# A change to a kernel

A Trainium2 kernel in Tile for eight cores. Each change is traced through the code before it is run; then its result is given, and at the end why.

## The inputs

From the reference program:

~~~python
kernel_name = 'mk_adaln_d1_jaxref_r4_b4c9d0'
~~~

The reference program's inputs, by name, type and shape, before any split over the cores:

~~~text
L0_attn_x: bfloat16 [1, 4096, 256]
L0_attn_Wq: bfloat16 [256, 256]
L0_attn_bq: bfloat16 [256]
L0_attn_Wk: bfloat16 [256, 256]
L0_attn_bk: bfloat16 [256]
L0_attn_Wv: bfloat16 [256, 256]
L0_attn_bv: bfloat16 [256]
L0_attn_Wo: bfloat16 [256, 256]
L0_attn_bo: bfloat16 [256]
L0_ffn_gate_w: bfloat16 [256, 8]
L0_ffn_gate_b: bfloat16 [8]
L0_ffn_W1: bfloat16 [8, 256, 1024]
L0_ffn_b1: bfloat16 [8, 1024]
L0_ffn_W2: bfloat16 [8, 1024, 256]
L0_ffn_b2: bfloat16 [8, 256]
L0_c: bfloat16 [1, 256]
L0_wmod: bfloat16 [256, 1536]
~~~

## The kernel

This version passes the check below.

~~~python
import concourse.bass as bass
import concourse.tile as tile
from concourse import mybir
from concourse.kernels.custom_comms.mesh import (
    tile_mesh_allgather_device,
    tile_mesh_alltoall_device,
)
from concourse.masks import make_identity
F32 = mybir.dt.float32
BF = mybir.dt.bfloat16
OP = mybir.AluOpType
AF = mybir.ActivationFunctionType
GROUPS = [list(range(8))]
ALL = ("core_a", "core_b", "hbm")
S, D, HD = 4096, 256, 16
NB = 8
E, FF = 8, 1024
SHIFT = 0.25
def input_shard_spec():
    return {
        "L0_attn_Wq": (None, ALL),
        "L0_attn_Wk": (None, ALL),
        "L0_attn_Wv": (None, ALL),
        "L0_attn_bq": (ALL,),
        "L0_attn_bk": (ALL,),
    }
def kernel(tc: tile.TileContext, ins: dict, outs: list) -> None:
    nc = tc.nc
    x = ins["L0_attn_x"]
    out = outs[0]
    pid = nc.sync.partition_id()
    from contextlib import ExitStack
    with ExitStack() as es:
        cst = es.enter_context(tc.sbuf_pool(name="cst", bufs=1))
        wrk = es.enter_context(tc.sbuf_pool(name="wrk", bufs=2))
        ppool = es.enter_context(tc.sbuf_pool(name="ppool", bufs=4))
        post = es.enter_context(tc.sbuf_pool(name="post", bufs=2))
        ps_s = es.enter_context(tc.psum_pool(name="ps_s", bufs=2))
        ps_o = es.enter_context(tc.psum_pool(name="ps_o", bufs=1))
        ps_m = es.enter_context(tc.psum_pool(name="ps_m", bufs=2))
        ps_y = es.enter_context(tc.psum_pool(name="ps_y", bufs=1))
        xt = []
        for b in range(NB):
            t = cst.tile([128, 4, D], BF, name=f"xt{b}")
            nc.sync.dma_start(out=t[:], in_=x[0, b * 512:(b + 1) * 512, :].rearrange("(t p) d -> p t d", p=128))
            xt.append(t)
            if b == 0:
                c_col = cst.tile([128, 2], BF, name="c_col")
                nc.scalar.dma_start(out=c_col[:], in_=ins["L0_c"][0, :].rearrange("(k p) -> p k", p=128))
                wmod = cst.tile([128, 2, 1536], BF, name="wmod")
                nc.scalar.dma_start(out=wmod[:], in_=ins["L0_wmod"].rearrange("(k p) n -> p k n", p=128))
                wqkv = cst.tile([128, 3, 2, 32], BF, name="wqkv")
                for i, n in enumerate(("Wq", "Wk", "Wv")):
                    nc.gpsimd.dma_start(out=wqkv[:, i], in_=ins["L0_attn_" + n].rearrange("(k p) n -> p k n", p=128))
                bq_col = cst.tile([128, 1], BF, name="bq_col")
                bk_col = cst.tile([128, 1], BF, name="bk_col")
                for t_, n in ((bq_col, "bq"), (bk_col, "bk")):
                    for g in range(4):
                        for s in range(2):
                            h = g % 2
                            nc.gpsimd.dma_start(
                                out=t_[32 * g + 16 * s:32 * g + 16 * s + 16, :],
                                in_=ins["L0_attn_" + n][16 * h:16 * h + 16].rearrange("(p o) -> p o", o=1))
        wo = cst.tile([128, 2, D], BF, name="wo")
        nc.scalar.dma_start(out=wo[:], in_=ins["L0_attn_Wo"].rearrange("(k p) n -> p k n", p=128))
        bv_col = cst.tile([128, 2], BF, name="bv_col")
        nc.scalar.dma_start(out=bv_col[:], in_=ins["L0_attn_bv"].rearrange("(k p) -> p k", p=128))
        bo_bc = cst.tile([128, D], BF, name="bo_bc")
        nc.scalar.dma_start(out=bo_bc[:], in_=ins["L0_attn_bo"].rearrange("(o n) -> o n", o=1).to_broadcast([128, D]))
        gw = cst.tile([128, 2, E], BF, name="gw")
        nc.scalar.dma_start(out=gw[:], in_=ins["L0_ffn_gate_w"].rearrange("(k p) n -> p k n", p=128))
        gb_bc = cst.tile([128, E], BF, name="gb_bc")
        nc.scalar.dma_start(out=gb_bc[:], in_=ins["L0_ffn_gate_b"].rearrange("(o n) -> o n", o=1).to_broadcast([128, E]))
        b1r = cst.tile([64, 128], BF, name="b1r")
        nc.scalar.dma_start(out=b1r[:], in_=ins["L0_ffn_b1"].rearrange("e (f p) -> (e f) p", p=128))
        b2 = cst.tile([E, D], BF, name="b2")
        nc.scalar.dma_start(out=b2[:], in_=ins["L0_ffn_b2"][:, :])
        xown = cst.tile([128, 4, D], BF, name="xown")
        for j in range(4):
            nc.sync.dma_start(out=xown[:, j], in_=x[0, bass.ds(pid * 128 + j * 1024, 128), :])
        w1, w2 = [], []
        for e in range(E):
            a = cst.tile([128, 2, FF], BF, name=f"w1_{e}")
            nc.sync.dma_start(out=a[:], in_=ins["L0_ffn_W1"][e].rearrange("(k p) n -> p k n", p=128))
            w1.append(a)
            a = cst.tile([128, 8, D], BF, name=f"w2_{e}")
            nc.sync.dma_start(out=a[:], in_=ins["L0_ffn_W2"][e].rearrange("(f p) n -> p f n", p=128))
            w2.append(a)
        ident = cst.tile([128, 128], BF, name="ident")
        make_identity(nc, ident[:])
        zeros = cst.tile([128, 512], BF, name="zeros")
        nc.vector.memset(zeros[:], 0.0)
        mhalf = cst.tile([128, 4], F32, name="mhalf")
        nc.gpsimd.memset(mhalf[:], -0.5)
        rid = cst.tile([128, 1], mybir.dt.int32, name="rid")
        nc.gpsimd.iota(rid[:], pattern=[[0, 1]], base=0, channel_multiplier=1)
        rb = cst.tile([128, 1], mybir.dt.int32, name="rb")
        nc.vector.tensor_scalar(rb[:], rid[:], 16, None, OP.bitwise_and)
        notind = cst.tile([128, 1], F32, name="notind")
        nc.vector.tensor_scalar(notind[:], rb[:], 1.0 / 16.0, None, OP.mult)
        ind = cst.tile([128, 1], F32, name="ind")
        nc.vector.tensor_scalar(ind[:], notind[:], -1.0, 1.0, OP.mult, OP.add)
        bq = cst.tile([128, 1], F32, name="bq")
        nc.vector.tensor_copy(bq[:], bq_col[:])
        tb = cst.tile([128, 1], F32, name="tb")
        nc.vector.scalar_tensor_tensor(tb[:], bq[:], notind[:], ind[:], OP.mult, OP.add)
        kb = cst.tile([128, 1], F32, name="kb")
        nc.vector.tensor_tensor(kb[:], bk_col[:], ind[:], OP.mult)
        kb2 = cst.tile([128, 1], F32, name="kb2")
        nc.vector.scalar_tensor_tensor(kb2[:], notind[:], -SHIFT, kb[:], OP.mult, OP.add)
        wqd = cst.tile([128, 2, 4, 2, 16], BF, name="wqd")
        wkd = cst.tile([128, 2, 4, 2, 16], BF, name="wkd")
        nc.vector.memset(wkd[:], 0.0)
        for k in range(2):
            for g in range(2):
                sq = wqkv[:, 0, k, :].rearrange("p (h i) -> p h i", h=2)
                sk = wqkv[:, 1, k, :].rearrange("p (h i) -> p h i", h=2)
                for s in range(2):
                    nc.gpsimd.tensor_copy(wqd[:, k, 2 * g:2 * g + 2, s, :], sq)
                nc.gpsimd.tensor_copy(wkd[:, k, 2 * g:2 * g + 2, 0, :], sk)
        vaug = cst.tile([128, 32, 2, 17], BF, name="vaug")
        nc.gpsimd.memset(vaug[:, :, :, 16:17], 1.0)
        th = cst.tile([128, 2], F32, name="th")
        nc.scalar.activation(th[:], c_col[:], AF.Tanh, scale=0.5)
        sg = cst.tile([128, 2], F32, name="sg")
        nc.vector.tensor_scalar(sg[:], th[:], 0.5, 0.5, OP.mult, OP.add)
        sc_c = cst.tile([128, 2], BF, name="sc_c")
        nc.vector.tensor_tensor(sc_c[:], sg[:], c_col[:], OP.mult)
        sc_b = cst.tile([128, 2, 128], BF, name="sc_b")
        nc.vector.tensor_copy(sc_b[:], sc_c[:].unsqueeze(2).to_broadcast([128, 2, 128]))
        mps = ps_m.tile([128, 512], F32, name="mm", tag="mm")
        for vi, v in enumerate((0, 1, 3, 4)):
            for ch in range(2):
                col = 2 * vi + ch
                for k in range(2):
                    nc.tensor.matmul(mps[:, col:col + 1], wmod[:, k, 256 * v + 128 * ch:256 * v + 128 * ch + 128],
                                     sc_c[:, k:k + 1], start=(k == 0), stop=(k == 1))
        mcol = cst.tile([128, 4, 2], F32, name="mcol")
        nc.vector.tensor_copy(mcol[:].rearrange("p a b -> p (a b)"), mps[:, 0:8])
        for vi in (1, 3):
            nc.vector.tensor_scalar(mcol[:, vi], mcol[:, vi], 1.0, None, OP.add)
        sa, ca, sb, cb = (mcol[:, i] for i in range(4))
        gates = []
        def post_setup():
            for gi, v in enumerate((2, 5)):
                gps = ps_m.tile([128, 512], F32, name="mm", tag="mm")
                for k in range(2):
                    nc.tensor.matmul(gps[:, 0:D], sc_b[:, k, :], wmod[:, k, 256 * v:256 * v + 256],
                                     start=(k == 0), stop=(k == 1))
                graw = cst.tile([128, D], F32, name=f"graw{gi}")
                nc.vector.tensor_copy(graw[:], gps[:, 0:D])
                sgn = cst.tile([128, D], F32, name=f"sgn{gi}")
                nc.vector.tensor_scalar(sgn[:], graw[:], 0.0, 2.0, OP.is_ge, OP.mult)
                nc.vector.tensor_scalar(sgn[:], sgn[:], -1.0, None, OP.add)
                nc.vector.tensor_tensor(graw[:], graw[:], sgn[:], OP.mult)
                g_ = cst.tile([128, D], F32, name=f"g{gi}")
                nc.vector.scalar_tensor_tensor(g_[:], graw[:], 0.25, sgn[:], OP.max, OP.mult)
                gates.append(g_)
            ga = gates[0]
            bvb = cst.tile([128, 2, 128], BF, name="bvb")
            nc.vector.tensor_copy(bvb[:], bv_col[:].unsqueeze(2).to_broadcast([128, 2, 128]))
            bps = ps_m.tile([128, 512], F32, name="mm", tag="mm")
            for k in range(2):
                nc.tensor.matmul(bps[:, 0:D], bvb[:, k, :], wo[:, k, :], start=(k == 0), stop=(k == 1))
            boe = cst.tile([128, D], F32, name="boe")
            nc.vector.tensor_tensor(boe[:], bps[:, 0:D], bo_bc[:], OP.add)
            nc.vector.tensor_tensor(boe[:], boe[:], ga[:], OP.mult)
            wog = cst.tile([128, 2, D], BF, name="wog")
            for k in range(2):
                nc.vector.tensor_tensor(wog[:, k], wo[:, k], ga[:], OP.mult)
            xr = cst.tile([128, 4, D], F32, name="xr")
            for j in range(4):
                nc.gpsimd.tensor_tensor(xr[:, j], xown[:, j], boe[:], OP.add)
            b1ps = ps_m.tile([128, 64], BF, name="mm", tag="mm")
            nc.tensor.transpose(b1ps[:], b1r[:], ident[0:64, 0:64])
            b1c = cst.tile([128, 64], F32, name="b1c")
            nc.vector.tensor_copy(b1c[:], b1ps[:])
            return wog, xr, b1c
        hT = cst.tile([128, 2, S], BF, name="hT")
        QT, KT = [], []
        def qkv(b):
            mv = wrk.tile([128, 4, 2], F32, name="mv")
            for t in range(4):
                st = wrk.tile([128, 6], F32, name="st", bufs=4)
                nc.vector.bn_stats(st[:], xt[b][:, t, :])
                nc.vector.bn_aggr(mv[:, t, :], st[:])
            ve = wrk.tile([128, 4], F32, name="ve")
            nc.gpsimd.tensor_scalar(ve[:], mv[:, :, 1], 1.0, 1e-5, OP.mult, OP.add)
            rs = wrk.tile([128, 4], F32, name="rs")
            nc.gpsimd.tensor_tensor(rs[:], ve[:], mhalf[:], OP.pow)
            tp = ps_m.tile([128, 2, 4, 128], BF, name="tp", tag="mm")
            for t in range(4):
                hh = wrk.tile([128, D], BF, name="hh", bufs=4)
                nc.vector.tensor_scalar(hh[:], xt[b][:, t, :], mv[:, t, 0:1], rs[:, t:t + 1], OP.subtract, OP.mult)
                for k in range(2):
                    nc.tensor.transpose(tp[:, k, t, :], hh[:, 128 * k:128 * k + 128], ident[:])
            sl = slice(512 * b, 512 * b + 512)
            for k in range(2):
                nc.vector.tensor_scalar(hT[:, k, sl], tp[:, k].rearrange("p a b -> p (a b)"),
                                        ca[:, k:k + 1], sa[:, k:k + 1], OP.mult, OP.add)
            qp = ps_m.tile([128, 512], F32, name="mm", tag="mm")
            for k in range(2):
                nc.tensor.matmul(qp[:], wqd[:, k].rearrange("p a b c -> p (a b c)"), hT[:, k, sl], start=(k == 0), stop=(k == 1))
            qt_ = wrk.tile([128, 512], F32, name="qt_")
            nc.vector.tensor_scalar(qt_[:], qp[:], notind[:], tb[:], OP.mult, OP.add)
            q_ = cst.tile([128, 512], BF, name=f"QT{b}")
            nc.vector.scalar_tensor_tensor(q_[:], qp[:], bq[:], qt_[:], OP.add, OP.mult)
            QT.append(q_)
            kp = ps_m.tile([128, 512], F32, name="mm", tag="mm")
            for k in range(2):
                nc.tensor.matmul(kp[:], wkd[:, k].rearrange("p a b c -> p (a b c)"), hT[:, k, sl], start=(k == 0), stop=(k == 1))
            k_ = cst.tile([128, 512], BF, name=f"KT{b}")
            nc.vector.tensor_scalar(k_[:], kp[:], kb2[:], None, OP.add)
            KT.append(k_)
            vp = ps_m.tile([128, 4, 32], F32, name="vp", tag="mm")
            for t in range(4):
                for k in range(2):
                    nc.tensor.matmul(vp[:, t, :], hT[:, k, 512 * b + 128 * t:512 * b + 128 * t + 128], wqkv[:, 2, k, :],
                                     start=(k == 0), stop=(k == 1))
            nc.vector.tensor_copy(vaug[:, 4 * b:4 * b + 4, :, 0:16], vp[:].rearrange("p t (h i) -> p t h i", h=2))
        den = cst.tile([128, NB, 8], F32, name="den")
        def attention(b, send):
            o = ps_o.tile([128, 4, 2, 17], F32, name="o")
            nc.tensor.matmul(o[:].rearrange("p a b c -> p (a b c)"), zeros[:, 0:128], zeros[:, 0:136],
                             start=True, stop=False, skip_group_check=True)
            def kslice(g, j):
                return KT[j // 4][32 * g:32 * g + 32, 128 * (j % 4):128 * (j % 4) + 128]
            def run(width, segs):
                sp = ps_s.tile([128, 2, 512], F32, name="sp")
                for h in range(2):
                    for si, (c0, j, q0, nq, _) in enumerate(segs):
                        g = h + 2 * (segs[0][1] % 2)
                        nc.tensor.matmul(sp[:, h, c0:c0 + 128 * nq], kslice(g, j),
                                         QT[b][32 * g:32 * g + 32, 128 * q0:128 * (q0 + nq)],
                                         start=True, stop=True)
                p = ppool.tile([128, 2, 512], BF, name="p")
                nc.scalar.activation(p[:, :, 0:width], sp[:, :, 0:width], AF.Exp, scale=0.25)
                for (c0, j, q0, nq, masked) in segs:
                    if masked:
                        nc.gpsimd.affine_select(p[:, :, c0:c0 + 128], p[:, :, c0:c0 + 128],
                                                pattern=[[0, 2], [1, 128]], compare_op=OP.is_ge,
                                                fill=0.0, base=0, channel_multiplier=-1)
                for (c0, j, q0, nq, _) in segs:
                    for t in range(nq):
                        for h in range(2):
                            nc.tensor.matmul(o[:, q0 + t, h, :], p[:, h, c0 + 128 * t:c0 + 128 * t + 128],
                                             vaug[:, j, h, :], start=False, stop=False, skip_group_check=True)
            for j in range(4 * b + 2):
                run(512, [(0, j, 0, 4, j == 4 * b + 1)])
            if b < 7:
                run(512, [(0, 4 * b + 2, 1, 3, True), (384, 4 * b + 4, 3, 1, True)])
            else:
                run(384, [(0, 4 * b + 2, 1, 3, True)])
            run(256, [(0, 4 * b + 3, 2, 2, True)])
            ov = o[:].rearrange("p a b c -> p (a b) c")
            nc.vector.tensor_copy(den[:, b, :], ov[:, :, 16])
            rden = wrk.tile([128, 8], F32, name="rden")
            nc.vector.reciprocal(rden[:], den[:, b, :])
            nc.vector.tensor_tensor(
                send.rearrange("p t (h i) -> p (t h) i", h=2), ov[:, :, 0:16],
                rden[:].unsqueeze(2).to_broadcast([128, 8, 16]), OP.mult)
        def ln_stats(src, tag):
            st = post.tile([128, 6], F32, name="pst")
            nc.vector.bn_stats(st[:], src)
            mv = post.tile([128, 2], F32, name="pmv")
            nc.vector.bn_aggr(mv[:], st[:])
            ve = post.tile([128, 1], F32, name="pve")
            nc.gpsimd.tensor_scalar(ve[:], mv[:, 1:2], 1.0, 1e-5, OP.mult, OP.add)
            rs = post.tile([128, 1], F32, name="prs")
            nc.gpsimd.tensor_tensor(rs[:], ve[:], mhalf[:, 0:1], OP.pow)
            return mv, rs
        x2s, h2s, combs, b2ts = {}, {}, {}, {}
        def after(j, send):
            rec = post.tile([128, 8, 32], BF, name=f"rec{j}", bufs=1)
            tile_mesh_alltoall_device(tc, rec[:], send[:], replica_groups=GROUPS, stream="a2a")
            tp = ps_m.tile([128, 2, 128], BF, name="tp2", tag="mm")
            rv = rec[:].rearrange("p r f -> p (r f)")
            for k in range(2):
                nc.tensor.transpose(tp[:, k, :], rv[:, 128 * k:128 * k + 128], ident[:])
            aT = post.tile([128, 2, 128], BF, name="aT")
            nc.vector.tensor_copy(aT[:], tp[:])
            wp = ps_m.tile([128, 512], F32, name="mm", tag="mm")
            for k in range(2):
                nc.tensor.matmul(wp[:, 0:D], aT[:, k, :], wog[:, k, :], start=(k == 0), stop=(k == 1))
            x2 = post.tile([128, D], F32, name=f"x2_{j}", bufs=1)
            nc.vector.tensor_tensor(x2[:], wp[:, 0:D], xr[:, j], OP.add)
            mv, rs = ln_stats(x2[:], "p")
            h2 = post.tile([128, D], BF, name="h2")
            nc.vector.tensor_scalar(h2[:], x2[:], mv[:, 0:1], rs[:], OP.subtract, OP.mult)
            tp = ps_m.tile([128, 2, 128], BF, name="tp2", tag="mm")
            for k in range(2):
                nc.tensor.transpose(tp[:, k, :], h2[:, 128 * k:128 * k + 128], ident[:])
            h2T = post.tile([128, 2, 128], BF, name=f"h2T{j}", bufs=1)
            for k in range(2):
                nc.vector.tensor_scalar(h2T[:, k, :], tp[:, k, :], cb[:, k:k + 1], sb[:, k:k + 1], OP.mult, OP.add)
            gp = ps_m.tile([128, 512], F32, name="mm", tag="mm")
            for k in range(2):
                nc.tensor.matmul(gp[:, 0:E], h2T[:, k, :], gw[:, k, :], start=(k == 0), stop=(k == 1))
            gs = post.tile([128, E], F32, name="gs")
            nc.vector.tensor_tensor(gs[:], gp[:, 0:E], gb_bc[:], OP.add)
            m8 = post.tile([128, 8], F32, name="m8")
            i8 = post.tile([128, 8], mybir.dt.uint32, name="i8")
            nc.vector.max(m8[:], gs[:])
            nc.vector.max_index(i8[:], m8[:], gs[:])
            i8f = post.tile([128, 2], F32, name="i8f")
            nc.vector.tensor_copy(i8f[:], i8[:, 0:2])
            dm = post.tile([128, 1], F32, name="dm")
            nc.vector.tensor_tensor(dm[:], m8[:, 1:2], m8[:, 0:1], OP.subtract)
            ex = post.tile([128, 1], F32, name="ex")
            nc.scalar.activation(ex[:], dm[:], AF.Exp)
            pr = post.tile([128, 2], F32, name="pr")
            nc.vector.tensor_scalar(pr[:, 1:2], ex[:], 1.0, None, OP.add)
            nc.vector.reciprocal(pr[:, 0:1], pr[:, 1:2])
            nc.vector.tensor_tensor(pr[:, 1:2], ex[:], pr[:, 0:1], OP.mult)
            comb = post.tile([128, E], F32, name=f"comb{j}", bufs=1)
            c2 = post.tile([128, E], F32, name="c2")
            nc.vector.tensor_scalar(c2[:], iota8[:], i8f[:, 1:2], pr[:, 1:2], OP.is_equal, OP.mult)
            nc.vector.tensor_scalar(comb[:], iota8[:], i8f[:, 0:1], pr[:, 0:1], OP.is_equal, OP.mult)
            nc.vector.tensor_tensor(comb[:], comb[:], c2[:], OP.add)
            cbf = post.tile([128, E], BF, name="cbf")
            nc.vector.tensor_copy(cbf[:], comb[:])
            cp = ps_m.tile([128, 128], BF, name="cp", tag="mm")
            nc.tensor.transpose(cp[0:E, :], cbf[:], ident[:])
            cT = post.tile([E, 128], BF, name="cT")
            nc.vector.tensor_copy(cT[:], cp[0:E, :])
            bp = ps_m.tile([128, 512], F32, name="mm", tag="mm")
            nc.tensor.matmul(bp[:, 0:D], cT[:], b2[:], start=True, stop=True)
            b2t = post.tile([128, D], F32, name=f"b2t{j}", bufs=1)
            nc.vector.tensor_copy(b2t[:], bp[:, 0:D])
            x2s[j], h2s[j], combs[j], b2ts[j] = x2, h2T, comb, b2t
        def moe(j):
            acc = b2ts[j]
            for e in range(E):
                y = ps_y.tile([128, D], F32, name="y")
                hs = []
                for half in range(2):
                    hp = ps_m.tile([128, 4, 128], F32, name="hp", tag="mm")
                    for f in range(4):
                        ff = 4 * half + f
                        for k in range(2):
                            nc.tensor.matmul(hp[:, f, :], w1[e][:, k, 128 * ff:128 * ff + 128], h2s[j][:, k, :],
                                             start=(k == 0), stop=(k == 1))
                    hb = post.tile([128, 4, 128], BF, name="hb", bufs=4)
                    for f in range(4):
                        ff = 4 * half + f
                        nc.vector.tensor_scalar(hb[:, f, :], hp[:, f, :], b1c[:, 8 * e + ff:8 * e + ff + 1], 0.0, OP.add, OP.max)
                    for f in range(4):
                        ff = 4 * half + f
                        nc.tensor.matmul(y[:], hb[:, f, :], w2[e][:, ff, :], start=(ff == 0), stop=(ff == 7))
                nacc = post.tile([128, D], F32, name="acc", bufs=3)
                nc.vector.scalar_tensor_tensor(nacc[:], y[:], combs[j][:, e:e + 1], acc[:], OP.mult, OP.add)
                acc = nacc
            t_ = post.tile([128, D], F32, name="fin")
            nc.gpsimd.tensor_tensor(t_[:], acc[:], gates[1][:], OP.mult)
            x3 = post.tile([128, D], BF, name=f"x3_{j}", bufs=1)
            nc.gpsimd.tensor_tensor(x3[:], t_[:], x2s[j][:], OP.add)
            ev = post.tile([128, 8, D], BF, name=f"ev{j}", bufs=1)
            tile_mesh_allgather_device(tc, ev[:], x3[:], "R p f -> S p R f", replica_groups=GROUPS, stream="out")
            nc.sync.dma_start(out=out[0, 1024 * j:1024 * j + 1024, :].rearrange("(r p) d -> p r d", p=128), in_=ev[:])
        iota8i = cst.tile([128, E], mybir.dt.int32, name="iota8i")
        nc.gpsimd.iota(iota8i[:], pattern=[[1, E]], base=0, channel_multiplier=0)
        iota8 = cst.tile([128, E], F32, name="iota8")
        nc.vector.tensor_copy(iota8[:], iota8i[:])
        qkv(0)
        send = None
        for b in range(NB):
            if b + 1 < NB:
                qkv(b + 1)
            if b == 0:
                wog, xr, b1c = post_setup()
            if b % 2 == 0:
                send = post.tile([128, 8, 32], BF, name=f"send{b // 2}", bufs=1)
            attention(b, send[:, 4 * (b % 2):4 * (b % 2) + 4, :])
            if b % 2 == 1:
                after(b // 2, send)
        for j in range(4):
            moe(j)
~~~

## The check

Each version is built for the chip and then run in the instruction-level simulator with its race detector on. The run must end, and the outputs must be finite and agree with the reference within bounds. A version can fail by a data race, a semaphore race, a deadlock, NaN or inf, wrong values, a read of memory that it has not written, or a refusal by the build. The simulator fills memory that was never written with NaN and refuses most reads of bytes that still belong to an earlier tile. Tile gives a tile its slot at its first write; tiles of one tag take their slots in the order in which the code first writes them, while other ready work may be reordered; a deadlock over slots is found when the kernel is built.

## Change 1, to the kernel above

~~~diff
--- before.py
+++ after.py
@@ -15,6 +15,7 @@
 S, D, HD = 4096, 256, 16
 NB = 8
 E, FF = 8, 1024
+BLK = [(0, 128), (1024, 128), (2048, 128), (3072, 64), (3584, 64)]
 SHIFT = 0.25
 def input_shard_spec():
     return {
@@ -33,12 +34,11 @@
     with ExitStack() as es:
         cst = es.enter_context(tc.sbuf_pool(name="cst", bufs=1))
         wrk = es.enter_context(tc.sbuf_pool(name="wrk", bufs=2))
-        ppool = es.enter_context(tc.sbuf_pool(name="ppool", bufs=4))
+        ppool = es.enter_context(tc.sbuf_pool(name="ppool", bufs=6))
         post = es.enter_context(tc.sbuf_pool(name="post", bufs=2))
-        ps_s = es.enter_context(tc.psum_pool(name="ps_s", bufs=2))
-        ps_o = es.enter_context(tc.psum_pool(name="ps_o", bufs=1))
-        ps_m = es.enter_context(tc.psum_pool(name="ps_m", bufs=2))
-        ps_y = es.enter_context(tc.psum_pool(name="ps_y", bufs=1))
+        ps_s = es.enter_context(tc.psum_pool(name="ps_s", bufs=3))
+        ps_x = es.enter_context(tc.psum_pool(name="ps_x", bufs=1))
+        ps_m = es.enter_context(tc.psum_pool(name="ps_m", bufs=1))
         xt = []
         for b in range(NB):
             t = cst.tile([128, 4, D], BF, name=f"xt{b}")
@@ -75,9 +75,10 @@
         nc.scalar.dma_start(out=b1r[:], in_=ins["L0_ffn_b1"].rearrange("e (f p) -> (e f) p", p=128))
         b2 = cst.tile([E, D], BF, name="b2")
         nc.scalar.dma_start(out=b2[:], in_=ins["L0_ffn_b2"][:, :])
-        xown = cst.tile([128, 4, D], BF, name="xown")
-        for j in range(4):
-            nc.sync.dma_start(out=xown[:, j], in_=x[0, bass.ds(pid * 128 + j * 1024, 128), :])
+        xown = cst.tile([128, 5, D], BF, name="xown")
+        nc.vector.memset(xown[64:128, 3:5, :], 0.0)
+        for j, (q0, T) in enumerate(BLK):
+            nc.sync.dma_start(out=xown[0:T, j], in_=x[0, bass.ds(pid * T + q0, T), :])
         w1, w2 = [], []
         for e in range(E):
             a = cst.tile([128, 2, FF], BF, name=f"w1_{e}")
@@ -168,17 +169,19 @@
             wog = cst.tile([128, 2, D], BF, name="wog")
             for k in range(2):
                 nc.vector.tensor_tensor(wog[:, k], wo[:, k], ga[:], OP.mult)
-            xr = cst.tile([128, 4, D], F32, name="xr")
-            for j in range(4):
+            xr = cst.tile([128, 5, D], F32, name="xr")
+            for j in range(5):
                 nc.gpsimd.tensor_tensor(xr[:, j], xown[:, j], boe[:], OP.add)
             b1ps = ps_m.tile([128, 64], BF, name="mm", tag="mm")
             nc.tensor.transpose(b1ps[:], b1r[:], ident[0:64, 0:64])
-            b1c = cst.tile([128, 64], F32, name="b1c")
-            nc.vector.tensor_copy(b1c[:], b1ps[:])
-            return wog, xr, b1c
-        hT = cst.tile([128, 2, S], BF, name="hT")
-        QT, KT = [], []
-        def qkv(b):
+            nb1 = cst.tile([128, 64], BF, name="nb1")
+            nc.vector.tensor_scalar(nb1[:], b1ps[:], -1.0, None, OP.mult)
+            return wog, xr, nb1
+        X = ps_x.tile([128, 512], F32, name="X")
+        XO = X[:, 0:136].rearrange("p (a c) -> p a c", c=17)
+        nc.tensor.matmul(X[:], zeros[:, 0:128], zeros[:], start=True, stop=False, skip_group_check=True)
+        QT, KT = {}, {}
+        def g_qkv(b):
             mv = wrk.tile([128, 4, 2], F32, name="mv")
             for t in range(4):
                 st = wrk.tile([128, 6], F32, name="st", bufs=4)
@@ -188,111 +191,145 @@
             nc.gpsimd.tensor_scalar(ve[:], mv[:, :, 1], 1.0, 1e-5, OP.mult, OP.add)
             rs = wrk.tile([128, 4], F32, name="rs")
             nc.gpsimd.tensor_tensor(rs[:], ve[:], mhalf[:], OP.pow)
+            hh = []
+            for t in range(4):
+                h_ = wrk.tile([128, D], BF, name="hh", bufs=8)
+                nc.vector.tensor_scalar(h_[:], xt[b][:, t, :], mv[:, t, 0:1], rs[:, t:t + 1], OP.subtract, OP.mult)
+                hh.append(h_)
+            yield
             tp = ps_m.tile([128, 2, 4, 128], BF, name="tp", tag="mm")
             for t in range(4):
-                hh = wrk.tile([128, D], BF, name="hh", bufs=4)
-                nc.vector.tensor_scalar(hh[:], xt[b][:, t, :], mv[:, t, 0:1], rs[:, t:t + 1], OP.subtract, OP.mult)
                 for k in range(2):
-                    nc.tensor.transpose(tp[:, k, t, :], hh[:, 128 * k:128 * k + 128], ident[:])
-            sl = slice(512 * b, 512 * b + 512)
+                    nc.tensor.transpose(tp[:, k, t, :], hh[t][:, 128 * k:128 * k + 128], ident[:])
+            hT = wrk.tile([128, 2, 512], BF, name="hT")
+            sl = slice(0, 512)
             for k in range(2):
                 nc.vector.tensor_scalar(hT[:, k, sl], tp[:, k].rearrange("p a b -> p (a b)"),
                                         ca[:, k:k + 1], sa[:, k:k + 1], OP.mult, OP.add)
-            qp = ps_m.tile([128, 512], F32, name="mm", tag="mm")
-            for k in range(2):
-                nc.tensor.matmul(qp[:], wqd[:, k].rearrange("p a b c -> p (a b c)"), hT[:, k, sl], start=(k == 0), stop=(k == 1))
+            yield
+            qk = ps_s.tile([128, 2, 512], F32, name="sp")
+            for k in range(2):
+                nc.tensor.matmul(qk[:, 0], wqd[:, k].rearrange("p a b c -> p (a b c)"), hT[:, k, sl], start=(k == 0), stop=(k == 1))
+            for k in range(2):
+                nc.tensor.matmul(qk[:, 1], wkd[:, k].rearrange("p a b c -> p (a b c)"), hT[:, k, sl], start=(k == 0), stop=(k == 1))
             qt_ = wrk.tile([128, 512], F32, name="qt_")
-            nc.vector.tensor_scalar(qt_[:], qp[:], notind[:], tb[:], OP.mult, OP.add)
+            nc.vector.tensor_scalar(qt_[:], qk[:, 0], notind[:], tb[:], OP.mult, OP.add)
             q_ = cst.tile([128, 512], BF, name=f"QT{b}")
-            nc.vector.scalar_tensor_tensor(q_[:], qp[:], bq[:], qt_[:], OP.add, OP.mult)
-            QT.append(q_)
-            kp = ps_m.tile([128, 512], F32, name="mm", tag="mm")
-            for k in range(2):
-                nc.tensor.matmul(kp[:], wkd[:, k].rearrange("p a b c -> p (a b c)"), hT[:, k, sl], start=(k == 0), stop=(k == 1))
+            nc.vector.scalar_tensor_tensor(q_[:], qk[:, 0], bq[:], qt_[:], OP.add, OP.mult)
+            QT[b] = q_
             k_ = cst.tile([128, 512], BF, name=f"KT{b}")
-            nc.vector.tensor_scalar(k_[:], kp[:], kb2[:], None, OP.add)
-            KT.append(k_)
+            nc.vector.tensor_scalar(k_[:], qk[:, 1], kb2[:], None, OP.add)
+            KT[b] = k_
             vp = ps_m.tile([128, 4, 32], F32, name="vp", tag="mm")
             for t in range(4):
                 for k in range(2):
-                    nc.tensor.matmul(vp[:, t, :], hT[:, k, 512 * b + 128 * t:512 * b + 128 * t + 128], wqkv[:, 2, k, :],
+                    nc.tensor.matmul(vp[:, t, :], hT[:, k, 128 * t:128 * t + 128], wqkv[:, 2, k, :],
                                      start=(k == 0), stop=(k == 1))
             nc.vector.tensor_copy(vaug[:, 4 * b:4 * b + 4, :, 0:16], vp[:].rearrange("p t (h i) -> p t h i", h=2))
+            yield
         den = cst.tile([128, NB, 8], F32, name="den")
-        def attention(b, send):
-            o = ps_o.tile([128, 4, 2, 17], F32, name="o")
-            nc.tensor.matmul(o[:].rearrange("p a b c -> p (a b c)"), zeros[:, 0:128], zeros[:, 0:136],
-                             start=True, stop=False, skip_group_check=True)
-            def kslice(g, j):
-                return KT[j // 4][32 * g:32 * g + 32, 128 * (j % 4):128 * (j % 4) + 128]
-            def run(width, segs):
-                sp = ps_s.tile([128, 2, 512], F32, name="sp")
+        def kslice(g, j):
+            return KT[j // 4][32 * g:32 * g + 32, 128 * (j % 4):128 * (j % 4) + 128]
+        def groups(b):
+            gs = [(512, [(0, j, 0, 4, j == 4 * b + 1)]) for j in range(4 * b + 2)]
+            if b < NB - 1:
+                gs.append((512, [(0, 4 * b + 2, 1, 3, True), (384, 4 * b + 4, 3, 1, True)]))
+            else:
+                gs.append((384, [(0, 4 * b + 2, 1, 3, True)]))
+            gs.append((256, [(0, 4 * b + 3, 2, 2, True)]))
+            return gs
+        def scores(b, grp, par):
+            width, segs = grp
+            sp = ps_s.tile([128, 2, 512], F32, name="sp")
+            for (c0, j, q0, nq, _) in segs:
                 for h in range(2):
-                    for si, (c0, j, q0, nq, _) in enumerate(segs):
-                        g = h + 2 * (segs[0][1] % 2)
-                        nc.tensor.matmul(sp[:, h, c0:c0 + 128 * nq], kslice(g, j),
-                                         QT[b][32 * g:32 * g + 32, 128 * q0:128 * (q0 + nq)],
-                                         start=True, stop=True)
-                p = ppool.tile([128, 2, 512], BF, name="p")
-                nc.scalar.activation(p[:, :, 0:width], sp[:, :, 0:width], AF.Exp, scale=0.25)
-                for (c0, j, q0, nq, masked) in segs:
-                    if masked:
-                        nc.gpsimd.affine_select(p[:, :, c0:c0 + 128], p[:, :, c0:c0 + 128],
-                                                pattern=[[0, 2], [1, 128]], compare_op=OP.is_ge,
-                                                fill=0.0, base=0, channel_multiplier=-1)
-                for (c0, j, q0, nq, _) in segs:
-                    for t in range(nq):
-                        for h in range(2):
-                            nc.tensor.matmul(o[:, q0 + t, h, :], p[:, h, c0 + 128 * t:c0 + 128 * t + 128],
-                                             vaug[:, j, h, :], start=False, stop=False, skip_group_check=True)
-            for j in range(4 * b + 2):
-                run(512, [(0, j, 0, 4, j == 4 * b + 1)])
-            if b < 7:
-                run(512, [(0, 4 * b + 2, 1, 3, True), (384, 4 * b + 4, 3, 1, True)])
-            else:
-                run(384, [(0, 4 * b + 2, 1, 3, True)])
-            run(256, [(0, 4 * b + 3, 2, 2, True)])
-            ov = o[:].rearrange("p a b c -> p (a b) c")
-            nc.vector.tensor_copy(den[:, b, :], ov[:, :, 16])
+                    g = h + 2 * par
+                    nc.tensor.matmul(sp[:, h, c0:c0 + 128 * nq], kslice(g, j),
+                                     QT[b][32 * g:32 * g + 32, 128 * q0:128 * (q0 + nq)], start=True, stop=True)
+            return sp
+        def expo(grp, sp):
+            width, segs = grp
+            p = ppool.tile([128, 2, 512], BF, name="p")
+            nc.scalar.activation(p[:, :, 0:width], sp[:, :, 0:width], AF.Exp, scale=0.25)
+            for (c0, j, q0, nq, masked) in segs:
+                if masked:
+                    nc.gpsimd.affine_select(p[:, :, c0:c0 + 128], p[:, :, c0:c0 + 128],
+                                            pattern=[[0, 2], [1, 128]], compare_op=OP.is_ge,
+                                            fill=0.0, base=0, channel_multiplier=-1)
+            return p
+        def pv(grp, p):
+            for (c0, j, q0, nq, _) in grp[1]:
+                for t in range(nq):
+                    for h in range(2):
+                        nc.tensor.matmul(XO[:, 2 * (q0 + t) + h, :], p[:, h, c0 + 128 * t:c0 + 128 * t + 128],
+                                         vaug[:, j, h, :], start=False, stop=False, skip_group_check=True)
+        def finish(b):
+            oraw = wrk.tile([128, 8, 17], F32, name="oraw")
+            nc.vector.tensor_copy(oraw[:], XO)
+            if b < NB - 1:
+                nc.vector.memset(X[:, 0:136], 0.0)
+            nc.vector.tensor_copy(den[:, b, :], oraw[:, :, 16])
             rden = wrk.tile([128, 8], F32, name="rden")
             nc.vector.reciprocal(rden[:], den[:, b, :])
-            nc.vector.tensor_tensor(
-                send.rearrange("p t (h i) -> p (t h) i", h=2), ov[:, :, 0:16],
-                rden[:].unsqueeze(2).to_broadcast([128, 8, 16]), OP.mult)
-        def ln_stats(src, tag):
+            j = b // 2 if b < 6 else b - 3
+            T = BLK[j][1]
+            if T == 128:
+                if b % 2 == 0:
+                    sends[j] = post.tile([128, 8, 32], BF, name=f"send{j}", bufs=1)
+                nc.vector.tensor_tensor(
+                    sends[j][:, 4 * (b % 2):4 * (b % 2) + 4, :].rearrange("p t (h i) -> p (t h) i", h=2), oraw[:, :, 0:16],
+                    rden[:].unsqueeze(2).to_broadcast([128, 8, 16]), OP.mult)
+            else:
+                sends[j] = post.tile([64, 8, 32], BF, name=f"send{j}", bufs=1)
+                for u in range(2):
+                    pr = slice(64 * u, 64 * u + 64)
+                    for h in range(2):
+                        nc.vector.tensor_tensor(
+                            sends[j][:].rearrange("p (t u) (h i) -> p t u h i", u=2, h=2)[:, :, u, h, :],
+                            oraw[pr].rearrange("p (t h) i -> p t h i", h=2)[:, :, h, 0:16],
+                            rden[pr].rearrange("p (t h) -> p t h", h=2)[:, :, h].unsqueeze(2).to_broadcast([64, 4, 16]), OP.mult)
+            if T == 64 or b % 2 == 1:
+                rec = post.tile([128, 8, 32], BF, name=f"rec{j}", bufs=1)
+                if T == 64:
+                    nc.gpsimd.memset(rec[64:128], 0.0)
+                tile_mesh_alltoall_device(tc, rec[0:T], sends[j][:], replica_groups=GROUPS, stream="a2a")
+                recs[j] = rec
+        sends, recs = {}, {}
+        st_ = {}
+        def g_after(j):
+            T = BLK[j][1]
+            rec = recs[j]
+            tp = ps_m.tile([128, 2, 128], BF, name="tp2", tag="mm")
+            rv = rec[:].rearrange("p r f -> p (r f)")
+            for k in range(2):
+                nc.tensor.transpose(tp[:, k, :], rv[:, 128 * k:128 * k + 128], ident[:])
+            aT = post.tile([128, 2, 128], BF, name="aT")
+            nc.vector.tensor_copy(aT[:], tp[:])
+            yield
+            wp = ps_m.tile([128, 512], F32, name="mm", tag="mm")
+            for k in range(2):
+                nc.tensor.matmul(wp[:, 0:D], aT[:, k, :], wog[:, k, :], start=(k == 0), stop=(k == 1))
+            x2 = post.tile([128, D], F32, name=f"x2_{j}", bufs=1)
+            nc.vector.tensor_tensor(x2[:], wp[:, 0:D], xr[:, j], OP.add)
             st = post.tile([128, 6], F32, name="pst")
-            nc.vector.bn_stats(st[:], src)
+            nc.vector.bn_stats(st[:], x2[:])
             mv = post.tile([128, 2], F32, name="pmv")
             nc.vector.bn_aggr(mv[:], st[:])
             ve = post.tile([128, 1], F32, name="pve")
             nc.gpsimd.tensor_scalar(ve[:], mv[:, 1:2], 1.0, 1e-5, OP.mult, OP.add)
             rs = post.tile([128, 1], F32, name="prs")
             nc.gpsimd.tensor_tensor(rs[:], ve[:], mhalf[:, 0:1], OP.pow)
-            return mv, rs
-        x2s, h2s, combs, b2ts = {}, {}, {}, {}
-        def after(j, send):
-            rec = post.tile([128, 8, 32], BF, name=f"rec{j}", bufs=1)
-            tile_mesh_alltoall_device(tc, rec[:], send[:], replica_groups=GROUPS, stream="a2a")
-            tp = ps_m.tile([128, 2, 128], BF, name="tp2", tag="mm")
-            rv = rec[:].rearrange("p r f -> p (r f)")
-            for k in range(2):
-                nc.tensor.transpose(tp[:, k, :], rv[:, 128 * k:128 * k + 128], ident[:])
-            aT = post.tile([128, 2, 128], BF, name="aT")
-            nc.vector.tensor_copy(aT[:], tp[:])
-            wp = ps_m.tile([128, 512], F32, name="mm", tag="mm")
-            for k in range(2):
-                nc.tensor.matmul(wp[:, 0:D], aT[:, k, :], wog[:, k, :], start=(k == 0), stop=(k == 1))
-            x2 = post.tile([128, D], F32, name=f"x2_{j}", bufs=1)
-            nc.vector.tensor_tensor(x2[:], wp[:, 0:D], xr[:, j], OP.add)
-            mv, rs = ln_stats(x2[:], "p")
             h2 = post.tile([128, D], BF, name="h2")
             nc.vector.tensor_scalar(h2[:], x2[:], mv[:, 0:1], rs[:], OP.subtract, OP.mult)
+            yield
+            yield
             tp = ps_m.tile([128, 2, 128], BF, name="tp2", tag="mm")
             for k in range(2):
                 nc.tensor.transpose(tp[:, k, :], h2[:, 128 * k:128 * k + 128], ident[:])
             h2T = post.tile([128, 2, 128], BF, name=f"h2T{j}", bufs=1)
             for k in range(2):
                 nc.vector.tensor_scalar(h2T[:, k, :], tp[:, k, :], cb[:, k:k + 1], sb[:, k:k + 1], OP.mult, OP.add)
+            yield
             gp = ps_m.tile([128, 512], F32, name="mm", tag="mm")
             for k in range(2):
                 nc.tensor.matmul(gp[:, 0:E], h2T[:, k, :], gw[:, k, :], start=(k == 0), stop=(k == 1))
@@ -312,66 +349,175 @@
             nc.vector.tensor_scalar(pr[:, 1:2], ex[:], 1.0, None, OP.add)
             nc.vector.reciprocal(pr[:, 0:1], pr[:, 1:2])
             nc.vector.tensor_tensor(pr[:, 1:2], ex[:], pr[:, 0:1], OP.mult)
-            comb = post.tile([128, E], F32, name=f"comb{j}", bufs=1)
+            cc = post.tile([128, E], F32, name="cc")
             c2 = post.tile([128, E], F32, name="c2")
             nc.vector.tensor_scalar(c2[:], iota8[:], i8f[:, 1:2], pr[:, 1:2], OP.is_equal, OP.mult)
-            nc.vector.tensor_scalar(comb[:], iota8[:], i8f[:, 0:1], pr[:, 0:1], OP.is_equal, OP.mult)
-            nc.vector.tensor_tensor(comb[:], comb[:], c2[:], OP.add)
-            cbf = post.tile([128, E], BF, name="cbf")
-            nc.vector.tensor_copy(cbf[:], comb[:])
-            cp = ps_m.tile([128, 128], BF, name="cp", tag="mm")
-            nc.tensor.transpose(cp[0:E, :], cbf[:], ident[:])
-            cT = post.tile([E, 128], BF, name="cT")
-            nc.vector.tensor_copy(cT[:], cp[0:E, :])
-            bp = ps_m.tile([128, 512], F32, name="mm", tag="mm")
-            nc.tensor.matmul(bp[:, 0:D], cT[:], b2[:], start=True, stop=True)
-            b2t = post.tile([128, D], F32, name=f"b2t{j}", bufs=1)
-            nc.vector.tensor_copy(b2t[:], bp[:, 0:D])
-            x2s[j], h2s[j], combs[j], b2ts[j] = x2, h2T, comb, b2t
-        def moe(j):
-            acc = b2ts[j]
+            nc.vector.tensor_scalar(cc[:], iota8[:], i8f[:, 0:1], pr[:, 0:1], OP.is_equal, OP.mult)
+            comb = post.tile([128, E], BF, name="comb")
+            nc.vector.tensor_tensor(comb[:], cc[:], c2[:], OP.add)
+            st_[j] = (x2, h2T)
+            yield
+            yield
+            combB = post.tile([128, E, T], BF, name=f"combB{j}", bufs=1)
+            ne = 512 // 128
+            for e0 in range(0, E, ne):
+                cps = ps_m.tile([128, ne, 128], F32, name="mm", tag="mm")
+                for e in range(e0, e0 + ne):
+                    nc.tensor.matmul(cps[:, e - e0, :], comb[:, e:e + 1].to_broadcast([128, 128]), ident[:], start=True, stop=True)
+                nc.vector.tensor_copy(combB[:, e0:e0 + ne, :], cps[:, :, 0:T])
+                yield
+            cps = ps_m.tile([128, 128], BF, name="cp", tag="mm")
+            nc.tensor.transpose(cps[0:E, :], comb[:], ident[:])
+            nc.vector.tensor_copy(cT[0:E, :], cps[0:E, :])
+            st_[j] = (x2, h2T, combB)
+            yield
+        cT = cst.tile([128, 128], BF, name="cT")
+        nc.gpsimd.memset(cT[:], 0.0)
+        b2p = cst.tile([128, D], BF, name="b2p")
+        nc.gpsimd.memset(b2p[:], 0.0)
+        def g_b2p():
+            bp = ps_m.tile([128, 2, E], F32, name="mm", tag="mm")
             for e in range(E):
-                y = ps_y.tile([128, D], F32, name="y")
-                hs = []
-                for half in range(2):
-                    hp = ps_m.tile([128, 4, 128], F32, name="hp", tag="mm")
-                    for f in range(4):
-                        ff = 4 * half + f
+                for d in range(2):
+                    for f in range(8):
+                        nc.tensor.matmul(bp[:, d, e:e + 1], w2[e][:, f, 128 * d:128 * d + 128], nb1[:, 8 * e + f:8 * e + f + 1],
+                                         start=(f == 0), stop=(f == 7))
+                if e % 2 == 1 and e < E - 1:
+                    yield
+            bT = post.tile([128, 2, E], BF, name="bT", bufs=1)
+            nc.vector.tensor_scalar(bT[:], bp[:], -1.0, None, OP.mult)
+            yield
+            bq_ = ps_m.tile([128, D], BF, name="cp", tag="mm")
+            for d in range(2):
+                nc.tensor.transpose(bq_[0:E, 128 * d:128 * d + 128], bT[:, d, :], ident[:])
+            nc.vector.tensor_tensor(b2p[0:E, :], bq_[0:E, :], b2[:], OP.add)
+            yield
+        def g_moe(j):
+            T = BLK[j][1]
+            x2, h2T, combB = st_[j]
+            Y = X[:, 256:512] if T == 128 else X[:, 256:384]
+            nc.vector.memset(Y, 0.0)
+            nf = 512 // T
+            pend = []
+            def down(e, f0, hs):
+                for f in range(nf):
+                    ff = f0 + f
+                    if T == 128:
+                        nc.tensor.matmul(Y, hs[:, f, :], w2[e][:, ff, :], start=False, stop=False, skip_group_check=True)
+                    else:
+                        for d in range(2):
+                            nc.tensor.matmul(Y[:, T * d:T * d + T], w2[e][:, ff, 128 * d:128 * d + 128], hs[:, f, :],
+                                             start=False, stop=False, skip_group_check=True)
+            if T == 128:
+                nc.tensor.matmul(Y, cT[:], b2p[:], start=False, stop=False, skip_group_check=True)
+            else:
+                for d in range(2):
+                    nc.tensor.matmul(Y[:, T * d:T * d + T], b2p[:, 128 * d:128 * d + 128], cT[:, 0:T],
+                                     start=False, stop=False, skip_group_check=True)
+            for e in range(E):
+                for f0 in range(0, 8, nf):
+                    hp = ps_m.tile([128, nf, T], F32, name="hp", tag="mm")
+                    for f in range(nf):
                         for k in range(2):
-                            nc.tensor.matmul(hp[:, f, :], w1[e][:, k, 128 * ff:128 * ff + 128], h2s[j][:, k, :],
+                            nc.tensor.matmul(hp[:, f, :], w1[e][:, k, 128 * (f0 + f):128 * (f0 + f) + 128], h2T[:, k, 0:T],
                                              start=(k == 0), stop=(k == 1))
-                    hb = post.tile([128, 4, 128], BF, name="hb", bufs=4)
-                    for f in range(4):
-                        ff = 4 * half + f
-                        nc.vector.tensor_scalar(hb[:, f, :], hp[:, f, :], b1c[:, 8 * e + ff:8 * e + ff + 1], 0.0, OP.add, OP.max)
-                    for f in range(4):
-                        ff = 4 * half + f
-                        nc.tensor.matmul(y[:], hb[:, f, :], w2[e][:, ff, :], start=(ff == 0), stop=(ff == 7))
-                nacc = post.tile([128, D], F32, name="acc", bufs=3)
-                nc.vector.scalar_tensor_tensor(nacc[:], y[:], combs[j][:, e:e + 1], acc[:], OP.mult, OP.add)
-                acc = nacc
-            t_ = post.tile([128, D], F32, name="fin")
-            nc.gpsimd.tensor_tensor(t_[:], acc[:], gates[1][:], OP.mult)
-            x3 = post.tile([128, D], BF, name=f"x3_{j}", bufs=1)
-            nc.gpsimd.tensor_tensor(x3[:], t_[:], x2s[j][:], OP.add)
-            ev = post.tile([128, 8, D], BF, name=f"ev{j}", bufs=1)
+                    hm = post.tile([128, nf, T], BF, name="hm", tag="hm", bufs=3)
+                    nc.vector.tensor_tensor(hm[:], hp[:], nb1[:, 8 * e + f0:8 * e + f0 + nf].unsqueeze(2).to_broadcast([128, nf, T]), OP.max)
+                    hs = post.tile([128, nf, T], BF, name="hs", tag="hs", bufs=5)
+                    nc.gpsimd.tensor_tensor(hs[:], hm[:], combB[:, e:e + 1, :].to_broadcast([128, nf, T]), OP.mult)
+                    pend.append((e, f0, hs))
+                    if len(pend) > 2:
+                        down(*pend.pop(0))
+                    yield
+            while pend:
+                down(*pend.pop(0))
+                yield
+            x3 = post.tile([T, D], BF, name=f"x3_{j}", bufs=1)
+            t_ = post.tile([T, D], F32, name="fin")
+            if T == 128:
+                nc.vector.tensor_tensor(t_[:], Y, gates[1][:], OP.mult)
+            else:
+                yT = post.tile([128, 2, T], BF, name="yT")
+                nc.vector.tensor_copy(yT[:], Y.rearrange("p (d t) -> p d t", d=2))
+                yp = ps_m.tile([T, D], BF, name="cp", tag="mm")
+                for d in range(2):
+                    nc.tensor.transpose(yp[:, 128 * d:128 * d + 128], yT[:, d, :], ident[:])
+                nc.vector.tensor_tensor(t_[:], yp[:], gates[1][0:T], OP.mult)
+            nc.vector.tensor_tensor(x3[:], t_[:], x2[0:T], OP.add)
+            ev = post.tile([T, 8, D], BF, name=f"ev{j}", tag="ev", bufs=2)
             tile_mesh_allgather_device(tc, ev[:], x3[:], "R p f -> S p R f", replica_groups=GROUPS, stream="out")
-            nc.sync.dma_start(out=out[0, 1024 * j:1024 * j + 1024, :].rearrange("(r p) d -> p r d", p=128), in_=ev[:])
+            q0 = BLK[j][0]
+            nc.sync.dma_start(out=out[0, q0:q0 + 8 * T, :].rearrange("(r p) d -> p r d", p=T), in_=ev[:])
+            yield
         iota8i = cst.tile([128, E], mybir.dt.int32, name="iota8i")
         nc.gpsimd.iota(iota8i[:], pattern=[[1, E]], base=0, channel_multiplier=0)
         iota8 = cst.tile([128, E], F32, name="iota8")
         nc.vector.tensor_copy(iota8[:], iota8i[:])
-        qkv(0)
-        send = None
-        for b in range(NB):
-            if b + 1 < NB:
-                qkv(b + 1)
-            if b == 0:
-                wog, xr, b1c = post_setup()
-            if b % 2 == 0:
-                send = post.tile([128, 8, 32], BF, name=f"send{b // 2}", bufs=1)
-            attention(b, send[:, 4 * (b % 2):4 * (b % 2) + 4, :])
-            if b % 2 == 1:
-                after(b // 2, send)
-        for j in range(4):
-            moe(j)
+        with tc.manual_schedule(engines={mybir.EngineType.PE}):
+            for _ in g_qkv(0):
+                pass
+            for _ in g_qkv(1):
+                pass
+            wog, xr, nb1 = post_setup()
+            qq = []
+            chains = []
+            ffn = []
+            def chain(j):
+                yield from g_after(j)
+                ffn.append(g_moe(j))
+            def step(lst):
+                while lst:
+                    try:
+                        next(lst[0])
+                        return True
+                    except StopIteration:
+                        lst.pop(0)
+                return False
+            cyc = 0
+            prev = None
+            waiting = []
+            for b in range(NB):
+                if 0 < b < NB - 1:
+                    qq.append(g_qkv(b + 1))
+                gs = groups(b)
+                for ci in range(0, len(gs), 2):
+                    ga, gb = gs[ci], gs[ci + 1]
+                    sa_ = scores(b, ga, 0)
+                    sb_ = scores(b, gb, 1)
+                    pa = expo(ga, sa_)
+                    pb = expo(gb, sb_)
+                    if prev:
+                        pv(prev[1], prev[2])
+                    step(qq)
+                    for w in list(waiting):
+                        if cyc >= w[0]:
+                            chains.append(w[1])
+                            waiting.remove(w)
+                    did = step(chains)
+                    step(ffn)
+                    if prev:
+                        pv(prev[3], prev[4])
+                        if prev[0] != b:
+                            finish(prev[0])
+                            pb_ = prev[0]
+                            if pb_ in (1, 3, 5, 6):
+                                waiting.append((cyc + 3, chain(pb_ // 2 if pb_ < 6 else pb_ - 3)))
+                    prev = (b, ga, pa, gb, pb)
+                    cyc += 1
+                    if b == 2 and ci == 0:
+                        qq.append(g_b2p())
+                while step(qq):
+                    pass
+            pv(prev[1], prev[2])
+            pv(prev[3], prev[4])
+            finish(NB - 1)
+            while step(chains):
+                step(ffn)
+            for _ in range(4):
+                step(ffn)
+            chains.append(chain(4))
+            while step(chains):
+                if len(ffn) == 1:
+                    step(ffn)
+            while step(ffn):
+                pass
~~~

### Trace

1. The hunks, in order.
   - `BLK` is new: five blocks, with T = 128, 128, 128, 64, 64.
   - Pools: `ppool` goes to 6 slots and `ps_s` to 3. `ps_o` and `ps_y` give way to `ps_x` (1 slot), and `ps_m` drops from 2 slots to 1.
   - `xown` and `xr` get 5 rows, with a memset of the unused partitions. `b1c` becomes the negated `nb1`.
   - One PSUM tile `X` holds the attention sums in columns 0:136 and the FFN sums in 256:512.
   - `qkv`, `after` and `moe` become generators. `g_qkv` puts Q and K in a tile named `sp` and keeps a local `hT`.
   - `finish` makes the sends and runs the all-to-all, with 64-partition blocks for b = 6 and 7.
   - `g_after` makes `combB` and the shared `cT`. `g_b2p` makes `b2p`. `g_moe` accumulates into `X`.
   - The driver interleaves the generators under `tc.manual_schedule(engines={mybir.EngineType.PE})`.

2. PSUM space. An `sp` tile is 2 × 512 fp32, which is 4 KiB or two banks. Three of them take 6 banks, `X` takes 1, and the single `mm` slot takes 1. The total is 8 of 8, so it fits. The Q/K tile is named `sp` too, so it shares those slots. Names act as tags, since `t = cst.tile(..., name=f"xt{b}")` keeps eight tiles live in a pool with `bufs=1`.

3. Does accumulating into `X` without a start flag add correctly? The opening matmul, `nc.tensor.matmul(X[:], zeros[:, 0:128], zeros[:], start=True, ...)`, writes all 512 columns on 128 partitions, so every written-bit is set and the data is zero. No later matmul into `X` uses `start=True`. The Trainium skill's PSUM page states that VectorE writes neither set nor clear the bits. The memsets of `X[:, 0:136]` and `Y` therefore restart a sum from zero, and the following matmuls add.

4. The 64-row blocks. `xown[64:128, 3:5]` is cleared, and `nc.gpsimd.memset(rec[64:128], 0.0)` clears what the exchange leaves out, so the 128-row transposes read written bytes. In `finish`, u = 1 reads `oraw[64:128]` and `rden[64:128]`. Both inputs start at partition 64, hence in the same quadrant. The output starts at partition 0, and the operand shapes are [64, 4, 16] throughout.

5. `ps_s` order in one cycle: `scores(b, ga, 0)` and `scores(b, gb, 1)` take two slots, and `g_qkv` may take the third. Each exponential depends only on its own scores, and the Q/K tile is consumed by VectorE before that generator yields. No slot there waits on PE work that comes later.

6. `ps_m` now has one slot for `tp`, `vp`, `mm`, `tp2`, `cp` and `hp`. Which generators keep such a tile live across a `yield`?
   - `g_qkv`: `tp` is consumed into `hT` before its yield, and `vp` is copied to `vaug` before its yield.
   - `g_after`: `tp`, `wp`, `gp`, and each `cps` are all read before the next yield.
   - `g_moe`: `hp` is read by the `OP.max` instruction before its yield.
   - `g_b2p`: `bp` is allocated first, and `if e % 2 == 1 and e < E - 1: yield` suspends after e = 1, 3 and 5. The read `nc.vector.tensor_scalar(bT[:], bp[:], ...)` comes only after e = 7. `bp` therefore stays live over three suspensions.

7. Does another `mm` tile get written during such a suspension? Counting cycles:
   - b = 0 has 2 + 2 = 4 groups, so cyc 0–1.
   - b = 1 has 6 + 2 = 8 groups, so cyc 2–5.
   - b = 2 has 10 + 2 = 12 groups, so cyc 6–11.
   - At cyc 6 `prev[0]` is 1, so `finish(1)` runs and `waiting.append((cyc + 3, chain(...)))` stores (9, chain(0)). At the end of that cycle `qq.append(g_b2p())` runs, behind `g_qkv(3)`.
   - `g_qkv` has three yields, taken at cyc 6, 7 and 8.

8. At cyc 9, `step(qq)` gets StopIteration from `g_qkv(3)`, pops it, and its loop goes on to `g_b2p`. The `bp` matmuls for e = 0 and 1 are emitted, then it yields. In the same cycle `if cyc >= w[0]` is 9 >= 9, so chain(0) is added and `step(chains)` runs `g_after(0)`. That writes `tp = ps_m.tile([128, 2, 128], BF, name="tp2", tag="mm")` with two transposes. The `bp` matmuls for e = 2 and 3 follow at cyc 10, those for e = 4 and 5 at cyc 11, and those for e = 6 and 7 in `while step(qq)` after b = 2.

9. Can the transposes get their slot? With one `mm` slot, `tp2` needs `bp` released, and a tile's release depends on all its accessors. Those include the matmuls for e = 2 to 7 and the `bT` read. These matmuls stand after the `tp2` transposes on PE, and PE is the engine named in `manual_schedule`, so its written order is kept. The transposes wait for the later matmuls, and the later matmuls stand behind the transposes. This cycle does not depend on timing. The internals of `manual_schedule` are not printed; the keeping of order is read from its name, its engine set and the hand-built interleave.

10. Remaining place: `cT` is a single buffer. Can a later chain overwrite it before its `g_moe` reads it? `g_after` has 9 yields and `g_moe` has 16 + 2 + 1 = 19 at T = 128. Chain 0 ends at cyc 18, so moe(0) runs 18–36, moe(1) 37–55 and moe(2) from 56. Chains 1, 2 and 3 write `cT` at about cyc 31, 53 and 67. Each falls after the previous block's read (18, 37, 56) and before its own. After cyc 71, moe(2) has done 16 steps. Of the four extra `step(ffn)` calls, three exhaust its yields and the fourth starts moe(3), which reads `cT` before chain(4) begins. This ordering holds exactly.

11. SBUF: the 16 KiB `hT` goes, replaced by 2 × 2 KiB. `ev` falls from four slots to two. `combB` adds 8 KiB and `ppool` 4 KiB. Growth is small or negative.

12. Weighing: the PSUM sums, the zero-filled rows and `cT` hold. The one certain fault is the `bp` tile held across yields in a one-slot tag while `g_after(0)` claims that slot on the same ordered PE stream. A slot deadlock at build time is forecast, before any values exist.

Verdict before the run: it deadlocks (chance of passing: 5 in 100).

### Result

The version deadlocked.

~~~text
concourse.bass_interp.DeadlockException: Deadlock detected!
Tile hh_2003 (needed by I-2004, InstTensorScalarPtr from kernel.py::197) is waiting for a slot of tag 'hh' (without tag= or offset=, a tile's tag is its name) of pool 'wrk' (bufs=8); all of that tag's slots are held by hh_1090, hh_1092, hh_1094, hh_1096, hh_1441, hh_1443, hh_1445, hh_1447.
Tile tp2_867 (needed by I-868, InstMatmult from kernel.py::305) is waiting for a slot of tag 'mm' of pool 'ps_m' (bufs=1); all of that tag's slots are held by mm_834.
If the tiles on a line above must be live at the same time, raise bufs= for their tag or give some of them another tag.
Core 0, ins I-869, InstMatmult from kernel.py::305 deadlocked waiting for instruction I-868, InstMatmult from kernel.py::305 to start in instruction I-869
Core 0, ins I-871, InstTensorCopy from kernel.py::307 deadlocked waiting for instruction I-868, InstMatmult from kernel.py::305 to complete in instruction I-871
Core 0, ins I-871, InstTensorCopy from kernel.py::307 deadlocked waiting for instruction I-869, InstMatmult from kernel.py::305 to complete in instruction I-871
Core 0, ins I-872, InstMatmult from kernel.py::264 deadlocked waiting for instruction I-869, InstMatmult from kernel.py::305 to start in instruction I-872
Core 0, ins I-873, InstMatmult from kernel.py::264 deadlocked waiting for instruction I-872, InstMatmult from kernel.py::264 to start in instruction I-873
Core 0, ins I-874, InstMatmult from kernel.py::264 deadlocked waiting for instruction I-872, InstMatmult from kernel.py::264 to start in instruction I-874
Core 0, ins I-875, InstMatmult from kernel.py::264 deadlocked waiting for instruction I-874, InstMatmult from concourse/kernel
~~~

## Trying a fix

Steps 6 to 9 found it: `mm_834` is `bp` in the only `mm` slot, and `tp2_867` (line 305) is `g_after(0)`'s first transpose tile. The full `hh` tag likely follows from the blocked PE order. `bp` must reach its read without suspension.

~~~diff
--- before.py
+++ after.py
@@ -383,6 +383,4 @@
                         nc.tensor.matmul(bp[:, d, e:e + 1], w2[e][:, f, 128 * d:128 * d + 128], nb1[:, 8 * e + f:8 * e + f + 1],
                                          start=(f == 0), stop=(f == 7))
-                if e % 2 == 1 and e < E - 1:
-                    yield
             bT = post.tile([128, 2, E], BF, name="bT", bufs=1)
             nc.vector.tensor_scalar(bT[:], bp[:], -1.0, None, OP.mult)
~~~

All 128 `bp` matmuls and the `bT` read now come in one step, so no other `mm` tile is written between them. Every other generator reads its `mm` tile before yielding. `b2p` is finished by cycle 10, ahead of `g_moe(0)` at 18, and no memory is added. The remaining risk is a fault the deadlock hid, such as the 64-row exchanges or the shared `ev` slots, so passing is likely but not certain. Chance of passing: 76 in 100.

The patched version passed the check.

The pass confirms that `bp` across the yields was the fault, and that `bufs=8` for `hh` needed no change; it was not run on a chip. The patch cures the fault for the check. It gives up three suspension points, so the 128 `bp` matmuls stand in one stretch on PE. Instead, `ps_s` at 2 slots would free two banks for a tag of `bp`'s own, which no run tested.

## Why change 1 failed

The deciding rule comes from Tile: a slot is released only after all accessors of its tile. With one slot in a tag and a fixed PE order, a PE accessor of the held tile that is written behind the next tile's first matmul can never run. Before the change `ps_m` had two slots, each tile was written and read in one unbroken stretch, and PE order was not fixed by hand.

On a chip. The build stops while the instructions are being ordered, so no program exists and nothing reaches a chip.

The trace in hindsight. The forecast was right, and by the real cause. Steps 6 to 9 decided it: `bp` live over three suspensions, `g_after(0)` entering at cyc 9, the transposes ahead of the later matmuls on PE. Recounted, these hold: 4, 8 and 12 groups, cycles 0–1, 2–5 and 6–11; 9 yields in `g_after` and 19 in `g_moe`; the `cT` cycles 31, 53 and 67.

Step 9 rested on the unprinted `manual_schedule`; the message supports it, as I-869 and I-872 wait for an earlier PE instruction to start. The trace did not foresee the `hh` line, which is no separate fault. The patched version supports the closings for `X`, `cT` and the 64-row blocks in the simulator only.

To carry over. When straight-line code becomes interleaved generators under a fixed PE order, list each tile that has an access still to come at a `yield`, and check whether the tiles of its tag that other generators write before that access need more slots than the tag has free.
